# A change to a kernel

A Trainium2 kernel in raw Bass. Each change is traced through the code before it is run; then its result is given, and at the end why.

## The inputs

From the reference program:

~~~python
kernel_name = 'mk_seq_postln_d2_jaxref_r8_8f329f'
~~~

The reference program's inputs, by name, type and shape:

~~~text
L0_attn_x: float32 [2, 1024, 256]
L0_attn_w_qkv: float32 [256, 768]
L0_attn_w_out: float32 [256, 256]
L0_attn_ln_scale: float32 [16]
L0_attn_ln_bias: float32 [16]
L0_ffn_gate_w: float32 [2, 256]
L0_ffn_w_gate: float32 [2, 1024, 256]
L0_ffn_w_up: float32 [2, 1024, 256]
L0_ffn_w_down: float32 [2, 256, 1024]
L1_attn_Wq: float32 [256, 256]
L1_attn_bq: float32 [256]
L1_attn_Wk: float32 [256, 256]
L1_attn_bk: float32 [256]
L1_attn_Wv: float32 [256, 256]
L1_attn_bv: float32 [256]
L1_attn_Wo: float32 [256, 256]
L1_attn_bo: float32 [256]
L1_ffn_gate_w: float32 [256, 32]
L1_ffn_wg: float32 [32, 256, 96]
L1_ffn_wu: float32 [32, 256, 96]
L1_ffn_wd: float32 [32, 96, 256]
L1_ffn_sg: float32 [256, 192]
L1_ffn_su: float32 [256, 192]
L1_ffn_sd: float32 [192, 256]
~~~

## The kernel

This version passes the check below. Parts that the changes do not touch are left out, as marked.

~~~python
from contextlib import ExitStack
from itertools import count, zip_longest
import numpy as np
import concourse.bass as bass
from concourse import mybir
F32 = mybir.dt.float32
F32R = mybir.dt.float32r
BF16 = mybir.dt.bfloat16
I32 = mybir.dt.int32
ALU = mybir.AluOpType
ACT = mybir.ActivationFunctionType
X_AXIS = mybir.AxisListType.X
# ... lines 13 to 51 left out
class Signal:
    def __init__(self, sem, engine, step=1):
        self.sem, self.engine, self.step, self.at, self.sent = sem, engine, step, {}, 0
    def event(self, *name):
        if name not in self.at:
            self.at[name] = (len(self.at) + 1) * self.step
        return (self, *name)
# ... lines 59 to 74 left out
        slot = self.at
# ... lines 76 to 79 left out
class Attention:
    def __init__(self, layer, heads, softmax, buf, brief):
        self.layer, self.heads, self.softmax = layer, heads, softmax
        self.d = d = CH // heads
        self.rows = 32 if softmax else 64
# ... lines 85 to 105 left out
        if softmax:
# ... lines 107 to 118 left out
    def out_bank(self, c):
        return (7 if self.softmax else 6 + c) * BANK
# ... lines 121 to 124 left out
    def v_of(self, b):
        return self.late_v if self.softmax and b else self.v
# ... lines 127 to 130 left out
class SortedExperts:
    KEPT = (
        ("gw", [P, KB, 2]), ("gw_hi", [P, KB, 2], F32R), ("gw_lo", [P, KB, 2], F32R), ("logits", [P, TILES, 2]),
        ("top", [P, TILES]), ("prob", [P, TILES, 2]), ("chosen", [P, 2, TILES], BF16), ("coef", [P, BATCH, TILES]),
        ("ones_row", [P, TILES]), ("count", [P, 2, TILES]), ("upto", [P, 2, TILES]), ("place", [P, 2, TILES]),
# ... lines 136 to 138 left out
    def __init__(self, layer, kept, brief, first_xs):
# ... lines 140 to 143 left out
        (self.gw, self.gw_hi, self.gw_lo, self.logits, self.top, self.prob, self.chosen, self.coef, self.ones,
         self.count, self.upto, self.place, self.where, self.firsts, self.which, self.blank) = kept
# ... lines 146 to 202 left out
        self.back = [backs[:, i * TOP_K * CH:(i + 1) * TOP_K * CH].rearrange("p (k c) -> p k c", k=TOP_K) for i in range(2)]
    def by_expert(self, which, n):
        return self.ranks[:, which, 0:MANY * n].rearrange("p (e t) -> p e t", e=MANY)
    def by_chunk(self, n):
        return self.ranks[:, 0, 0:MANY * n]
    def by_tile(self, n):
        return self.ranks[:, 0, 0:MANY * n].rearrange("p (t e) -> p t e", e=MANY)
    def slot(self, n):
        return self.rest[:].rearrange("p t e -> p (t e)")[:, 0:MANY * n].rearrange("p (t e) -> p t e", e=MANY)
    def more(self, n):
        return self.rest[:].rearrange("p t e -> p (t e)")[:, 0:MANY * n].rearrange("p (e n) -> p e n", e=MANY)
    def all_weights(self, buf):
        self.w = buf("sp_w", [P, MANY, PER_EXPERT])
    def last_buffers(self, buf):
        late = buf("sp_back", [P, TILES, TOP_K, CH])
        self.back += [late[:, t] for t in range(TILES)]
MAX_PLANS = {
    3: ((3, 0, 4, 0),),
    0: ((0, 0, 1, 0), (2, 0, 3, 1)),
    1: ((5, 0, 2, 2), (1, 0, 2, 0)),
    4: ((4, 1, 5, 0),),
    5: ((5, 2, 6, 0),),
    6: ((6, 3, 7, 0),),
    7: ((7, 4, 8, 0),),
    8: ((7, 0, 4, 0),),
    9: ((4, 0, 2, 0), (6, 0, 3, 1)),
}
FIRST_PLANS, LATER_PLANS = (3, 0, 1), (8, 9, 4, 5, 6, 7)
PLAN_OF_STEP = (3, 0, 1, 8, 9, None, 4, 5, 6, 7)
MAX_BANK = 4
def key_steps(c):
# ... lines 234 to 239 stand in the diff
def first_query(c, key):
    return max(key - 4 * c, 0) * P
def weigh_parts(c, step):
    keys, _ = key_steps(c)[step]
    if len(keys) == 2:
        return [[(key, first_query(c, key), QCH, at)] for key, at in reversed(keys)]
    key, at = keys[0]
    q0 = first_query(c, key)
    mid = (q0 + QCH) // 2
    return [[(key, q0, mid, at)], [(key, mid, QCH, at + mid - q0)]]
def cut_places(A, g, t0, t1, which, half, slot):
    rows, slot = (A.q_rows, slot) if which == 0 else (A.k_rows, 0)
    hd = slice(g * A.group * A.d, (g + 1) * A.group * A.d)
    src = A.qk[:, t0:t1, which, hd].rearrange("p t (h e) -> p t h e", h=A.group)
    def put(at):
        return A.pieces(rows, slot)[:, t0:t1, :, at * A.d:(at + 1) * A.d]
    return put, src, rows, (((0, 1), (0, 2))[which][half], (2, 1)[which])
def products(pe, dst, lhs, rhs, last=True):
    terms = []
    for (lh, ll), (rh, rl) in zip(lhs, rhs):
        terms += [(lh, rh), (lh, rl), (ll, rh)]
    for i, (a, c) in enumerate(terms):
        inst = pe.matmul(dst, a, c, start=i == 0, stop=last and i == len(terms) - 1)
    return inst
def copy_on_pool(eng, out, in_):
    return eng.tensor_scalar(out, in_, 1.0, 0.0, ALU.mult, ALU.add)
def build_program(nc, ins, out):
    ctx = ExitStack()
    with ctx:
        def sb(name, shape, dt=F32, stack=ctx):
            return stack.enter_context(nc.sbuf_tensor(name, shape, dt))
        def signal(name, engine, step=1):
            return Signal(ctx.enter_context(nc.semaphore(name)), engine, step)
        psum = ctx.enter_context(nc.psum_tensor("psum", [P, 8 * BANK], F32))
        def pair_of_banks(slot, n=1024):
# ... lines 275 to 325 left out
        def loading(name):
            if name not in loaded:
                loaded[name] = signal(f"loaded_{name}", "DMA", DMA)
            return loaded[name].event()
# ... lines 330 to 357 left out
        raised = signal("raised", "DVE")
# ... lines 359 to 369 left out
        masks_set, clear = dve_set.event("masks"), [cleared.event(n) for n in range(2 * BATCH)][-1]
        def walk(work_of):
            latest = {}
            def do(unit, **what):
                if unit in work_of:
                    work_of[unit](**what)
            def mark(sig, *name):
                latest[sig.engine] = sig.event(*name)
                return latest[sig.engine]
            def fence():
                return tuple(latest.values())
            norm_count = count()
# ... lines 382 to 406 left out
            def plan_norm(g, by_sqrt=True):
                names = [("ln", g, next(norm_count), i) for i in range(5)]
                def moments():
# ... lines 410 to 413 left out
                    do("norm_moments", g=g, names=names, ready=ready, by_sqrt=by_sqrt)
# ... lines 415 to 437 left out
            def plan_attention(A, start, late=(), during=None, tail=(), amid=None):
                tail = list(tail)
                L, poly = A.layer, not A.softmax
# ... lines 441 to 445 left out
                if A.softmax:
# ... lines 447 to 465 left out
                qt_ring = (Ring(2), Ring(2)) if A.softmax else (Ring(4),)
                k_turned = [(), ()]
                if A.softmax:
# ... lines 469 to 473 left out
                def norm():
                    for part in plan_norm(norms_due.pop(0)):
# ... lines 476 to 480 left out
                for b in range(BATCH):
# ... lines 482 to 484 left out
                    def project(t):
# ... lines 486 to 491 left out
                        if A.softmax:
# ... lines 493 to 495 left out
                        if A.softmax:
# ... lines 497 to 526 left out
                    def cut_parts(g, t0=0, t1=TILES, hurry=False):
# ... lines 528 to 532 left out
                        def step(which, half):
# ... lines 534 to 539 left out
                            else:
                                done[-1].append(copy)
                                if poly:
# ... lines 543 to 566 left out
                    def turn_k(g, t0=0, t1=TILES):
# ... lines 568 to 573 left out
                        if poly and t1 == TILES:
# ... lines 575 to 588 left out
                    def max_places(g, plan, h0):
                        q_slot, _, q_ready = qt_at[g]
                        k_slot, _, k_ready = kt_at[g]
                        cut_before = (max_done["cut", g - 2],) if ("cut", g - 2) in max_done else ()
                        taken = [singles.take() for _ in range(2)]
                        gone = mark(max_scored, b, g, plan, h0)
                        for i, (slot, _) in enumerate(taken):
                            max_done[g] = mark(max_known, b, g, plan, h0 + i)
                            singles.give(slot, max_done[g])
                        if (plan, h0) == (LATER_PLANS[-1], 0):
                            qt_ring[0].give(q_slot, gone)
                        return dict(g=g, plan=plan, h0=h0, banks=tuple(MAX_BANK + slot for slot, _ in taken),
                                    free=tuple(free for _, free in taken), q_slot=q_slot, k_slot=k_slot,
                                    rows_ready=(*q_ready, *k_ready, *cut_before))
                    def max_unit(g, unit):
                        do("max_unit", A=A, b=b, before=before, maxima=max_places(g, *unit))
                    def cut_max(g, half):
                        if half:
                            max_done[g] = mark(max_known, b, g, "both")
                        mark(pool_cut, "max", b, g, half, 0)
                        max_done["cut", g] = mark(pool_cut, "max", b, g, half)
                        do("cut_max", A=A, b=b, g=g, half=half, slot=group[g][0], known=max_done[g])
                    def turn_max(g, half):
                        slot = group[g][0]
                        pair, pair_free = pairs.take()
                        gone = mark(turned, "max", b, g, half)
                        if half:
                            q_ring.give(slot, gone)
                        else:
                            qt_at["max", g] = (*qt_ring[1].take(), [])
                        q_slot, q_free, q_ready = qt_at["max", g]
                        q_out = mark(act_copied, "max", b, g, half)
                        pairs.give(pair, q_out)
                        q_ready.append(q_out)
# ... lines 623 to 630 stand in the diff
                        first, closes, oc, oc_free = n == 0, n == len(key_steps(c)) - 1, None, ()
                        bank_free = o_free[c] if first else ()
                        done = mark(weighed, L, b, quad, c, step, None)
                        probs_ring.give(slot, done)
                        if closes:
                            if c == 0:
                                o_turn[quad] = (*oc_ring.take(), [])
                            oc, oc_free = o_turn[quad][0:2]
                            o_out = mark(act_copied, "o", L, b, quad, c)
                            o_turn[quad][2].append(o_out)
                            o_free[c] = (o_out,)
                        do("weigh", A=A, b=b, quad=quad, c=c, step=step, part=None, slot=slot,
                           waits=(*ready, *bank_free), first=first, closes=closes, oc=oc, oc_free=oc_free)
                    def weigh_due(n):
                        for entry in [e for e in due if n - e[5] >= WEIGHTS_AHEAD + (e[2] >= 4 * e[1])]:
                            weigh(entry)
                    def weights(quad, c, step, maxima=((), ())):
                        keys, w = key_steps(c)[step]
                        p_slot, p_free = probs_ring.take()
                        ready = []
                        for h0 in (0, 2):
                            slot, slot_free = pairs.take()
                            if A.softmax:
                                q_slot, _, q_ready = qt_at["max", quad]
                                q_slot, q_ready, g = 2 + q_slot, (q_ready[c],), quad
                            else:
                                g = 2 * quad + h0 // 2
                                q_slot, _, q_ready = qt_at[g]
                            k_slot, _, k_ready = kt_at[g]
                            gone = mark(scored, L, b, quad, c, step, h0)
                            done = mark(exped, L, b, quad, c, step, h0)
                            pairs.give(slot, done)
                            on_act = (c, step, h0) in RAISED_ON_ACT
                            if on_act:
# ... lines 665 to 670 stand in the diff
                                qt_ring[-1].give(q_slot % 2 if A.softmax else q_slot, gone)
                            units = maxima[h0 // 2]
                            do("scores", A=A, b=b, quad=quad, c=c, step=step, h0=h0, p_slot=p_slot, p_free=p_free,
                               slot=slot, slot_free=slot_free, q_slot=q_slot, k_slot=k_slot,
                               rows_ready=(*q_ready, *k_ready), qk_done=tuple(qk_done), on_act=on_act,
# ... lines 676 to 681 stand in the diff
                            for key, _ in keys:
                                masked = mark(pool_raised, L, b, quad, c, step, "masked", key)
                            do("mask_weights", A=A, b=b, quad=quad, c=c, step=step, p_slot=p_slot, ready=tuple(ready))
                            ready = [masked]
                        n = next(steps_done)
                        due.append((quad, c, step, p_slot, tuple(ready), n))
                        weigh_due(n)
                    def normalize(quad, t0=0, t1=TILES):
                        for entry in [e for e in due if e[0] == quad and e[1] * 4 < t1]:
                            weigh(entry)
                        oc, _, o_ready = o_turn[quad]
                        pair, pair_free = pairs.take()
                        gone = mark(turned, "o", L, b, quad, t0)
                        if t1 == TILES:
                            oc_ring.give(oc, gone)
                        mark(normalized, L, b, quad, t0, "reciprocal")
                        done = mark(normalized, L, b, quad, t0)
                        pairs.give(pair, done)
                        do("normalize", A=A, b=b, quad=quad, t0=t0, t1=t1, oc=oc, o_ready=tuple(o_ready), pair=pair,
                           pair_free=pair_free, before=(*before, *late))
                        return done
                    out_turned = {}
                    def turn_out(c, ready):
                        cols = slice(c * 512, (c + 1) * 512)
                        out_turned[c] = plan_to_channels(("ao", L, b, c), [A.ao[:, 4 * c + i, :] for i in range(4)],
                                                         A.xt_hi[:, :, cols], A.xt_lo[:, :, cols], (ready,),
                                                         (latest["PE"],))
                    def project_out(c):
                        slot, slot_free = pairs.take()
                        g = 2 * b + c
                        mark(projected, L, b, "out", c)
                        done = mark(added, L, g)
                        pairs.give(slot, done)
                        do("project_out", A=A, b=b, c=c, slot=slot, slot_free=slot_free, turned_out=out_turned[c],
# ... lines 716 to 718 left out
                    def first_max(plan):
                        for unit in max_units((plan,)):
                            max_unit(0, unit)
                    for t in range(TILES + 2):
                        parts = [project(t)] if t < TILES else []
                        if poly:
# ... lines 725 to 728 left out
                        if tail:
                            tail.pop(0)()
                        if poly and t == HALF + 3:
# ... lines 732 to 734 left out
                        if A.softmax and t == HALF + 1:
                            cut(0, 0, HALF, hurry=True)
                            turn(0, 0, HALF)
                        if A.softmax and HALF + 1 < t < TILES:
                            first_max(FIRST_PLANS[t - HALF - 2])
                    if A.softmax:
# ... lines 741 to 746 left out
                    while tail:
                        tail.pop(0)()
                    for quad in range(A.quads):
# ... lines 750 to 752 left out
                        if quad:
                            between.append((3, lambda q=quad - 1: normalize(q)))
# ... lines 755 to 759 left out
                        if A.softmax:
# ... lines 761 to 765 left out
                            else:
                                for n, unit in enumerate(max_units(LATER_PLANS)):
                                    beside[n // 2].append((0, *unit))
                                for n, unit in enumerate(max_units()):
                                    beside[6 + (n // 2 if n < 8 else n - 4)].append((1, *unit))
# ... lines 771 to 787 left out
                        if quad == A.quads - 1:
                            half_done = []
                            between.append((8, lambda q=quad: half_done.append(normalize(q, 0, HALF))))
                            between.append((9, lambda: turn_out(0, half_done[0])))
                            between.append((10, lambda: project_out(0)))
                            if A.softmax and b == BATCH - 1:
                                between.append((9.9, norm))
                        between.sort(key=lambda p: p[0])
                        for n, (c, step) in enumerate(MIXED_STEPS if quad else FIRST_STEPS):
                            half_steps = weights(quad, c, step, beside[2 * n:2 * n + 2])
                            for at in (n, n + 0.5) if A.softmax else (n, n):
                                while between and between[0][0] <= at:
                                    between.pop(0)[1]()
                                next(half_steps, None)
# ... lines 802 to 806 left out
                    turn_out(1, normalize(A.quads - 1, HALF, TILES))
                    if b + 1 < BATCH:
                        first_chunk = x_to_channels(b + 1, 0, (latest["PE"],))
# ... lines 810 to 812 left out
                    project_out(1)
# ... lines 814 to 816 left out
            def plan_second_attention(A, start, late, w_ready, during, tail, amid):
# ... lines 818 to 838 left out
                def norm():
                    for part in plan_norm(norms_due.pop(0), False):
# ... lines 841 to 912 left out
                def max_places(G, plan, h0):
# ... lines 914 to 924 left out
                    return dict(b=b, g=g, plan=plan, h0=h0, banks=tuple(MAX_BANK + slot for slot, _ in taken),
                                free=tuple(free for _, free in taken), q_slot=q_slot, k_slot=k_slot,
                                rows_ready=(*q_ready, *k_ready, *cut_before))
                def max_unit(G, unit):
                    do("max_unit", A=A, before=start, maxima=max_places(G, *unit))
# ... lines 930 to 958 left out
                def weigh():
                    G, c, step, part, slot, ready = due.pop(0)
# ... lines 961 to 977 left out
                def weigh_due(half):
                    while due and len(due) > 2 * WEIGHTS_AHEAD - 1 - half + 2 * (due[0][1:4] == (0, 0, 0)):
                        weigh()
                def weights(G, c, step, maxima):
                    b, quad = divmod(G, quads)
                    keys, _ = key_steps(c)[step]
                    p_slot, p_free = probs_ring.take()
                    ready = []
                    for h0 in (0, 2):
# ... lines 987 to 999 left out
                        do("scores", A=A, b=b, quad=quad, c=c, step=step, h0=h0, p_slot=p_slot, p_free=p_free, slot=slot,
                           slot_free=slot_free, q_slot=2 + q_slot, k_slot=k_slot, rows_ready=(q_ready[c], *k_ready),
                           qk_done=(), on_act=False, before=start, maxima=max_places(*units[0]) if units else None)
                        for unit in units[1:]:
                            max_unit(unit[0], unit[1:])
# ... lines 1005 to 1007 left out
                    if keys[0][0] >= 4 * c:
                        for key, _ in keys:
                            masked = mark(pool_raised, L, b, quad, c, step, "masked", key)
                        do("mask_weights", A=A, b=b, quad=quad, c=c, step=step, p_slot=p_slot, ready=tuple(ready))
                        ready = [masked]
                    due.extend((G, c, step, part, p_slot, tuple(ready)) for part in range(2))
                def normalize(G, t0=0, t1=TILES):
                    b, quad = divmod(G, quads)
                    while due and due[0][0] == G and due[0][1] * 4 < t1:
# ... lines 1017 to 1025 left out
                    do("normalize", A=A, b=b, quad=quad, t0=t0, t1=t1, oc=oc, o_ready=tuple(o_ready), pair=pair,
# ... lines 1027 to 1029 left out
                def turn_out(b, c, k):
                    cols = slice(c * 512, (c + 1) * 512)
                    out_turned[b, c] = plan_half_to_channels(("ao", L, b, c), k, [A.ao[:, 4 * c + i, :] for i in range(4)],
                                                             A.xt_hi[:, :, cols], A.xt_lo[:, :, cols], (half_done[b, c],),
                                                             (latest["PE"],))
                def project_out(b, c):
# ... lines 1036 to 1040 left out
                    do("project_out", A=A, b=b, c=c, slot=slot, slot_free=slot_free, turned_out=out_turned[b, c],
# ... lines 1042 to 1044 left out
                def normalize_half(b, c):
                    half_done[b, c] = normalize((b + 1) * quads - 1, c * HALF, c * HALF + HALF)
                def bring_x(b, c):
                    xt_done[b, c] = x_to_channels(b, c, (latest["PE"],) if b else start)
                def bring_half_x(b, c, k):
                    cols = slice(c * 512, (c + 1) * 512)
                    xt_done[b, c] = plan_half_to_channels(("x", L, b, c), k, [x[:, b * TILES + 4 * c + i, :] for i in range(4)],
                                                          A.xt_hi[:, :, cols], A.xt_lo[:, :, cols], x_ready[2 * b + c],
                                                          (latest["PE"],))
# ... lines 1054 to 1068 left out
                for unit in units[0:2]:
                    max_unit(0, unit)
                cut(0, HALF, TILES, hurry=True)
                roots[0]()
                for unit in units[2:4]:
                    max_unit(0, unit)
                turn(0, HALF, TILES)
                for unit in units[4:6]:
                    max_unit(0, unit)
# ... lines 1078 to 1083 left out
                for G in range(last + 1):
# ... lines 1085 to 1087 left out
                    if G == 0:
                        for n, unit in enumerate(max_units(LATER_PLANS)):
                            beside[n // 2].append((0, *unit))
                        for n, unit in enumerate(max_units()):
                            beside[6 + (n // 2 if n < 8 else n - 4)].append((1, *unit))
# ... lines 1093 to 1105 left out
                    if quad:
                        between.append((2.5, lambda: normalize(G - 1)))
                    elif b:
                        between += [(1, lambda: normalize_half(0, 1)), (2, lambda: turn_out(0, 1, 0)), (2.8, lambda: turn_out(0, 1, 1)),
                                    (3.8, lambda: project_out(0, 1)),
# ... lines 1111 to 1118 left out
                    if quad == quads - 1:
                        between += [(5, lambda: normalize_half(1, 0)), (5.8, lambda: turn_out(1, 0, 0)), (6.2, lambda: turn_out(1, 0, 1)),
                                    (7, lambda: project_out(1, 0)),
                                    (7.1, lambda: early.extend(plan_norm(norms_due.pop(0)))), (7.5, lambda: early[0]()),
                                    (9, lambda: early[1]()), (9.1, lambda: early[2]())] if b else [
                                    (5.5, lambda: normalize_half(0, 0)), (6.8, lambda: turn_out(0, 0, 0)), (7.6, lambda: turn_out(0, 0, 1)), (8.5, lambda: project_out(0, 0))]
                    between.sort(key=lambda p: p[0])
                    for n, (c, step) in enumerate((c, step) for c in range(SEQ // QCH) for step in range(len(key_steps(c)))):
                        half_steps = weights(G, c, step, beside[2 * n:2 * n + 2])
                        for at in (n, n + 0.5):
                            while between and between[0][0] <= at:
                                between.pop(0)[1]()
                            next(half_steps, None)
# ... lines 1132 to 1134 left out
                next(ending)
                for _ in range(2):
                    weigh()
                next(ending)
                while due:
                    weigh()
                normalize_half(1, 1)
                next(ending)
# ... lines 1143 to 1145 left out
                next(ending)
                project_out(1, 1)
                laid_anew = fence()
                return laid_anew, unwound, [part for g in norms_due for part in plan_norm(g)]
            def plan_sorted_setup():
                loading(f"gw{sl}")
                mark(pool_set, "sorted", sl)
                for n in range(2 * BATCH):
                    cleared.event(n)
# ... lines 1155 to 1158 left out
            def plan_piece(i, free, on_pool):
                name, half, e = PIECES[i]
                box = {}
                def bring():
                    slot, slot_free = piece_ring.take()
                    box["slot"], box["in"] = slot, piece_in[slot].event(i)
# ... lines 1165 to 1174 left out
            def plan_route(b, hi, lo, free, take, give, by_expert, by_expert_free, turned_back):
# ... lines 1176 to 1204 left out
                def rank():
                    at, banks_free = take(1)
                    mark(hidden, sl, "rank", b)
                    mark(routed, sl, b, "count")
# ... lines 1209 to 1216 left out
                def scatter(t0):
                    for t in range(t0, t0 + 2):
                        scattered[b].event(t)
# ... lines 1220 to 1224 left out
            def bring_sorted(b, g, free):
                slot, slot_free = xs_ring.take()
                groups_in[b, g] = (slot, sorted_in[slot].event(b, g))
                do("bring_sorted", b=b, g=g, slot=slot, free=(*slot_free, *free))
            def during_attention(b, quad):
# ... lines 1230 to 1240 left out
                if quad == 2:
                    first = (latest["PE"],)
# ... lines 1243 to 1246 left out
                brief_free = (latest["PE"],)
# ... lines 1248 to 1258 left out
            def plan_sorted(start, norms):
# ... lines 1260 to 1317 left out
                def down(b, i, half, slot):
# ... lines 1319 to 1324 left out
                    if half:
# ... lines 1326 to 1329 left out
                        y_gone[y_slot] = y_stored[y_slot].event(b, i)
# ... lines 1331 to 1337 left out
                def gather(b, t0):
                    for t in range(t0, t0 + 2):
                        gathered[t].event(b)
# ... lines 1341 to 1371 left out
                for n, where in enumerate(order):
                    for part in extra.get(n, ()):
                        part()
                    if turns and order[min(n + 2, len(order) - 1)][0:2] == (turns[0][0], turns[0][1] * GROUP):
                        turn_group(*turns.pop(0))
# ... lines 1377 to 1383 left out
                    for _ in range(2):
                        if work and n >= 3:
                            work.pop(0)()
# ... lines 1387 to 1393 left out
                while work:
                    work.pop(0)()
# ... lines 1396 to 1413 left out
            def plan_many_route(part, dst, free):
# ... lines 1415 to 1460 left out
                def counts(take, give):
                    at, banks_free = take()
                    mark(hidden, ml, "rank", part)
                    mark(routed, ml, part, "count")
# ... lines 1465 to 1511 left out
                def scatter(first, n, after):
                    for i in range(first, first + n):
                        scattered[b].event("many", i)
                    do("many_scatter", part=part, first=first, n=n, after=after)
                return dict(turn=[lambda take, give, t=t: turn(t, take, give) for t in range(t0, t0 + n, 2)], logits=logits, by_token=by_token,
                            score=score, scores=(shares, best, others), pick=pick, picks=(own, share, rows_of), rank=rank, counts=counts,
                            ranks=(tiles_of, bases, ranked), slots=slots, slot_parts=(places, slots_of), go_on=go_on, experts=experts,
                            scatter_singly=[lambda i=i: scatter(i, 1, () if part else (latest["PE"],))
                                            for i in range(t0 * TOP_K, (t0 + n) * TOP_K)])
            def bring_experts(n, free):
                experts_in[n].event()
                do("bring_experts", n=n, free=free)
            pair_ring, pair_at = Ring(4), {}
            def bring_pair(p, free=()):
                slot, slot_free = pair_ring.take()
                pair_at[p] = (slot, pair_in[slot].event(p))
                do("bring_pair", p=p, slot=slot, free=(*slot_free, *free))
            def during_second(b, quad):
# ... lines 1530 to 1540 left out
                if quad == 2:
                    first = (latest["PE"],)
# ... lines 1543 to 1545 left out
                    return [(0.5 + 1.2 * n, part) for n, part in enumerate(parts)] + [(8.2, second_route[0]["scores"][0])]
                route = second_route[0]
                singly = route["scatter_singly"]
                if quad == 3:
                    (_, best, others), (own, share, rows_of) = route["scores"], route["picks"]
# ... lines 1551 to 1557 left out
                if quad == 6:
                    def bring_early():
                        early_free = (latest["PE"], latest["POOL"])
# ... lines 1561 to 1571 left out
                def bring():
                    brief_free = (latest["PE"],)
# ... lines 1574 to 1582 left out
                def turn_third(t):
                    if t == 0:
                        third = (latest["PE"],)
# ... lines 1586 to 1650 left out
            def plan_sparse(start, unwound, norms):
# ... lines 1652 to 1762 left out
                def pair_down(p):
# ... lines 1764 to 1773 left out
                    for n in range(2):
                        last_landed[y_slot] = landed[y_slot].event(p, n)
# ... lines 1776 to 1784 left out
                def bring_back(t, free):
                    slot, slot_free = back_ring.take() if t < TILES else (2 + t - TILES, ())
                    back_at[t] = (slot, back_in[slot].event(t))
# ... lines 1788 to 1803 left out
                def store(c):
                    do("store", c=c, ready=x_ready[c])
                    stored.event(c)
# ... lines 1807 to 1863 left out
        def scored_view(A, c, step, h0, p_slot, slot):
            w = key_steps(c)[step][1]
            view = pair_of_banks(slot).rearrange("p (h n) -> p h n", h=2)[:, :, 0:w]
            return view, A.probs[:, p_slot, h0:h0 + 2, 0:w]
# ... lines 1868 to 1883 left out
        def _(sync):
# ... lines 1885 to 1903 left out
            def attention_setup(A, start):
# ... lines 1905 to 1909 left out
                if not A.softmax:
# ... lines 1911 to 1987 left out
            walk(dict(begin=begin, attention_weights=attention_weights, attention_setup=attention_setup,
# ... lines 1989 to 1993 left out
        def _(pe):
# ... lines 1995 to 2006 left out
            def project(A, b, t, slot, slot_free, xt_done, w_ready, **_):
# ... lines 2008 to 2013 left out
                for k in range(KB):
                    for a, w in ((A.xt_hi, A.w_hi), (A.xt_hi, A.w_lo), (A.xt_lo, A.w_hi)):
                        opens = k == 0 and a is A.xt_hi and w is A.w_hi
                        closes = k == KB - 1 and a is A.xt_lo and not A.softmax
# ... lines 2018 to 2020 left out
                if A.softmax:
# ... lines 2022 to 2066 left out
            def scores(A, b, quad, c, step, h0, slot, slot_free, q_slot, k_slot, rows_ready, maxima, **_):
# ... lines 2068 to 2103 left out
            def normalize(A, b, quad, t0, t1, oc, o_ready, pair, pair_free, **_):
# ... lines 2105 to 2108 left out
            def project_out(A, b, c, slot, slot_free, turned_out, wo_ready, **_):
# ... lines 2110 to 2114 left out
                for i in range(4):
                    dst = psum[:, base + i * CH:base + (i + 1) * CH]
                    tk = slice((4 * c + i) * P, (4 * c + i + 1) * P)
                    inst = products(pe, dst, [(A.xt_hi[:, k, tk], A.xt_lo[:, k, tk]) for k in range(KB)],
                                    [(A.wo_hi[:, k, :], A.wo_lo[:, k, :]) for k in range(KB)], last=not A.softmax)
                    if A.softmax:
# ... lines 2121 to 2309 left out
            walk(dict(to_channels=to_channels, project=project, turn_q=turn_q, turn_k=turn_k, max_unit=max_unit, turn_max=turn_max, scores=scores,
                     keep_busy=keep_busy, weigh=weigh, normalize=normalize, project_out=project_out, sort_logits=sort_logits,
# ... lines 2312 to 2317 left out
        def _(act):
# ... lines 2319 to 2334 left out
            def project(A, b, t, slot, before, u_free, on_pool=False, **_):
# ... lines 2336 to 2338 left out
                q.wait_ge(pool_set, "late v" if A.softmax and b else "v", A.layer)
# ... lines 2340 to 2356 left out
            def cut(A, g, t0, t1, hurry, which, half, slot, name, waits):
# ... lines 2358 to 2363 left out
                if half and not A.softmax:
# ... lines 2365 to 2384 left out
            def scores(A, b, quad, c, step, h0, p_slot, p_free, slot, qk_done, on_act, **_):
                view, dst = scored_view(A, c, step, h0, p_slot, slot)
# ... lines 2387 to 2389 left out
                if A.softmax:
# ... lines 2391 to 2395 left out
                if on_act:
                    q.wait_ge(exped, A.layer, b, quad, c, step, h0)
                    act.activation(dst, dst, ACT.Square
                                   ).then_inc(exped.by(A.layer, b, quad, c, step, h0, "raised"), 1)
# ... lines 2400 to 2496 left out
            walk(dict(weights_cut=weights_cut, to_channels=to_channels, project=project, head_centre=head_centre,
                     head_root=head_root, cut=cut, turn_q=turn_q, turn_k=turn_k, turn_max=turn_max, scores=scores, piece_high=piece_high,
# ... lines 2499 to 2503 left out
        def _(dve):
# ... lines 2505 to 2512 left out
            def attention_setup(A, start):
                if not A.softmax:
# ... lines 2515 to 2530 left out
            def project(A, b, t, slot, before, u_free, on_pool=False, **_):
# ... lines 2532 to 2549 left out
                if A.softmax:
# ... lines 2551 to 2599 left out
            def cut(A, g, t0, t1, hurry, which, half, slot, name, waits):
# ... lines 2601 to 2606 left out
                                      ).then_inc(dve_cut.by(*name, 1), 1)
                elif A.softmax and which == 0:
                    for e in waits:
                        q.wait_ge(*e)
                    dve.memset(A.pieces(A.q_rows, slot)[:, t0:t1, :, 3 * A.d:3 * A.d + 2].bitcast(F32), 0.0
                               ).then_inc(dve_cut.by(*name, 2), 1)
            def max_unit(A, before, maxima):
                b, g, plan, h0, banks = [maxima[name] for name in ("b", "g", "plan", "h0", "banks")]
                parts = MAX_PLANS[plan]
                for e in before:
                    q.wait_ge(*e)
                for i in range(2):
                    q.wait_ge(max_scored, b, g, plan, h0 + i)
                    bank = psum[:, banks[i] * BANK:(banks[i] + 1) * BANK]
                    for tile, k0, k1, at in parts:
                        cols = 1 if (tile, at) in ((0, 0), (4, 0)) and len(parts) == 2 else k1 - k0
                        last = k1 == tile + 1
                        dst = A.neg_max[:, g % 2, 0 if last else 1, tile, h0 + i:h0 + i + 1]
                        src = bank[:, at * P:(at + cols) * P]
                        if last:
                            q.wait_ge(dve_set, "causal")
                            inst = dve.tensor_tensor_reduce(src, src, causal_bf[:, (4 - cols) * P:4 * P],
                                                            -1.0, -MASKED, ALU.add, ALU.min, dst)
                        else:
                            inst = dve.tensor_reduce(dst, src, X_AXIS, ALU.max, negate=True)
                    inst.then_inc(max_known.by(b, g, plan, h0 + i), 1)
            def cut_max(A, b, g, half, **_):
                if half:
                    nm = A.neg_max[:, g % 2, 0, HALF:TILES, :]
                    q.wait_ge(max_known, b, g, LATER_PLANS[-1], 1)
                    dve.tensor_tensor(nm, nm, A.neg_max[:, g % 2, 1, HALF:TILES, :], ALU.min
                                      ).then_inc(max_known.by(b, g, "both"), 1)
# ... lines 2639 to 2646 stand in the diff
            def normalize(A, b, quad, t0, t1, pair, before, **_):
                d, n = A.d, t1 - t0
                o = pair_of_banks(pair, n * P).rearrange("p (t h e) -> p t h e", t=n, h=4)
                rcp = A.o_rcp[:, quad % 2, t0:t1].unsqueeze(3)
                q.wait_ge(turned, "o", A.layer, b, quad, t0)
                for e in before:
                    q.wait_ge(*e)
                dve.reciprocal(rcp, o[:, :, :, d:d + 1]).then_inc(normalized.by(A.layer, b, quad, t0, "reciprocal"), 1)
                q.wait_ge(normalized, A.layer, b, quad, t0, "reciprocal")
                dst = A.ao[:, t0:t1, quad * 4 * d:(quad + 1) * 4 * d].rearrange("p t (h e) -> p t h e", h=4)
                dve.tensor_tensor(dst, o[:, :, :, 0:d], rcp.to_broadcast([P, n, 4, d]), ALU.mult
                                  ).then_inc(normalized.by(A.layer, b, quad, t0), 1)
            def project_out(A, b, c, slot, x_before, **_):
                g = 2 * b + c
                xs = x[:, 4 * g:4 * g + 4, :]
                q.wait_ge(projected, A.layer, b, "out", c)
                for e in x_before:
                    q.wait_ge(*e)
                dve.tensor_tensor(xs, pair_of_banks(slot).rearrange("p (t n) -> p t n", t=4), xs, ALU.add
                                  ).then_inc(added.by(A.layer, g), 1)
            def norm_moments(g, names, ready, by_sqrt):
                t0, t1 = 4 * g, 4 * g + 4
                for e in ready:
                    q.wait_ge(*e)
                for t in range(t0, t1):
                    inst = dve.bn_stats(ln_stats[:, t, :], x[:, t, :])
                inst.then_inc(normed.by(*names[0]), 1)
                q.wait_ge(normed, *names[0])
                for t in range(t0, t1):
                    inst = dve.bn_aggr(ln_mean_var[:, t, :], ln_stats[:, t, :])
                inst.then_inc(normed.by(*names[1]), 1)
                q.wait_ge(normed, *names[1])
# ... lines 2679 to 2764 left out
            def many_counts(part, at, **_):
# ... lines 2766 to 2769 left out
                dve.tensor_copy(M.by_expert(0, tiles), psum[:, at + n:at + 2 * n].rearrange("p (t e) -> p e t", e=MANY)
                                ).then_inc(routed.by(ml, part, "count"), 1)
                dve.tensor_copy(M.score[:, 0:tiles, 0:MANY], psum[:, at:at + n].rearrange("p (t e) -> p t e", e=MANY)
                                ).then_inc(routed.by(ml, part, "within"), 1)
            def many_tiles(part):
# ... lines 2775 to 2781 left out
                q.wait_ge(routed, ml, part, "count")
# ... lines 2783 to 2816 left out
            def many_ranked(part):
                tiles = PARTS[part][2]
                count, upto = M.by_expert(0, tiles), M.by_expert(1, tiles)
                q.wait_ge(routed, ml, part, "for over")
                dve.tensor_tensor(count, upto, count, ALU.subtract).then_inc(routed.by(ml, part, "before"), 1)
                q.wait_ge(routed, ml, part, "before")
                dve.tensor_tensor(M.slot(tiles), M.score[:, 0:tiles, 0:MANY], count.rearrange("p e t -> p t e"), ALU.add
# ... lines 2824 to 2841 left out
                dve.tensor_tensor(slot, slot, M.mask[:, 0:n, :], ALU.mult).then_inc(routed.by(ml, part, "slot"), 1)
# ... lines 2843 to 3000 left out
            def sort_rank(b, at, **_):
# ... lines 3002 to 3004 left out
                dve.tensor_copy(S.count[:], psum[:, at + 2 * TILES:at + 4 * TILES].rearrange("p (e t) -> p e t", e=2)
                                ).then_inc(routed.by(sl, b, "count"), 1)
                dve.tensor_copy(S.place[:], rank).then_inc(routed.by(sl, b, "within"), 1)
                q.wait_ge(routed, sl, b, "count")
                for e in range(2):
                    dve.tensor_tensor_scan(S.upto[:, e, :], S.ones[:], S.count[:, e, :], 0.0, ALU.mult, ALU.add
                                           ).then_inc(routed.by(sl, b, "upto", e), 1)
                q.wait_ge(routed, sl, b, "within")
                dve.tensor_tensor(S.place[:], S.place[:], S.count[:], ALU.subtract).then_inc(routed.by(sl, b, "less own"), 1)
# ... lines 3014 to 3028 left out
                                  pair_of_banks(pair, KB * GROUP * P).rearrange("p (k n) -> p k n", k=KB),
                                  S.xt_hi[:, x_slot].bitcast(F32), ALU.subtract).then_inc(dve_cut.by("group", b, g), 1)
            def sorted_gates(b, i, half, slot, h_slot, h_free, **_):
                q.wait_ge(silued, sl, b, i, half)
                q.wait_ge(hidden, sl, b, i, half, "up")
                for e in h_free:
                    q.wait_ge(*e)
                dve.tensor_tensor(S.hid[:, h_slot, :], psum[:, (2 * slot + 1) * BANK:(2 * slot + 2) * BANK],
                                  S.silu[:, h_slot, :], ALU.mult).then_inc(multiplied.by(sl, b, i, half), 1)
            def turn_hidden(b, i, half, bank, slot, free, **_):
                q.wait_ge(act_cut, "hidden", b, i, half)
                for e in free:
                    q.wait_ge(*e)
                dve.tensor_tensor(S.ht_lo[:, slot, :], psum[:, (4 + bank) * BANK:(5 + bank) * BANK],
                                  S.ht_hi[:, slot, :].bitcast(F32), ALU.subtract
                                  ).then_inc(dve_cut.by("hidden", b, i, half), 1)
            def sorted_down(b, i, half, bank, out, **_):
                if out is None:
                    return
                y_slot, _ = out
                q.wait_ge(act_copied, sl, "y", b, i)
                dve.tensor_tensor(S.y[:, y_slot, :], psum[:, (6 + bank) * BANK:(6 + bank) * BANK + CH],
                                  S.y[:, y_slot, :], ALU.add).then_inc(added.by(sl, "y", b, i), 1)
            def combine(b, c, x_before):
                for e in x_before:
                    q.wait_ge(*e)
                for t in range(4 * c, 4 * c + 4):
                    q.wait_ge(gathered[t], b)
                    xs = x[:, b * TILES + t, :]
                    inst = dve.scalar_tensor_tensor(xs, S.y_back[:, t, :], S.coef[:, b, t:t + 1], xs, ALU.mult, ALU.add)
                inst.then_inc(added.by(sl, "back", 2 * b + c), 1)
            walk(dict(begin=begin, attention_setup=attention_setup, weights_cut=weights_cut, to_channels=to_channels,
                     project=project, rope_sum=rope_sum, head_mean=head_mean, head_centre=head_centre, head_spread=head_spread,
                     head_root=head_root, head_scale=head_scale, cut=cut, max_unit=max_unit, cut_max=cut_max,
                     scores=scores, normalize=normalize, project_out=project_out, norm_moments=norm_moments,
                     norm_newton=norm_newton, norm_scale=norm_scale, many_setup=many_setup, many_by_token=many_by_token, piece_low=piece_low,
                     sort_by_token=sort_by_token, sort_choose=sort_choose, sort_rank=sort_rank, turn_group=turn_group,
                     sorted_gates=sorted_gates, turn_hidden=turn_hidden, sorted_down=sorted_down, combine=combine,
                     many_shares=many_shares, many_best=many_best, many_others=many_others, many_own=many_own, many_share=many_share, many_rows=many_rows, many_places=many_places, many_ranked=many_ranked, many_counts=many_counts, many_tiles=many_tiles,
                     many_bases=many_bases, many_slots=many_slots,
                     many_which=many_which, many_go_on=many_go_on, turn_pair=turn_pair, pair_gates=pair_gates,
                     turn_pair_hidden=turn_pair_hidden, shared_mult=shared_mult, shared_add=shared_add,
                     add_back=add_back))
        @block.gpsimd
        def _(pool):
            q = Queue(pool)
            def copy(dst, src):
                return copy_on_pool(pool, dst, src)
            def attention_setup(A, start, **_):
                L = A.layer
                for e in start:
                    q.wait_ge(*e)
                pool.memset(A.v[:], 1.0).then_inc(pool_set.by("v", L), 1)
                pool.memset(A.q_rows[:].bitcast(F32), 0.0).then_inc(pool_set.by("q", L), 1)
                pool.memset(A.k_rows[:].bitcast(F32), 0.0).then_inc(pool_set.by("k", L), 1)
                if A.softmax:
                    q.wait_ge(pool_set, "k", L)
                    pool.memset(A.pieces(A.k_rows, 0)[:, :, :, 3 * A.d:3 * A.d + 2].bitcast(F32), 1.0
                                ).then_inc(pool_set.by("k ones", L), 1)
                src = stage[:, KB * 3 * CH:KB * 4 * CH]
                hi = A.wo_hi[:, :, :].rearrange("p k n -> p (k n)")
                q.wait_ge(loaded[f"wo{L}"])
                copy(hi, src).then_inc(pool_cut.by("wo hi", L), 1)
                q.wait_ge(pool_cut, "wo hi", L)
                pool.tensor_tensor(A.wo_lo[:, :, :].rearrange("p k n -> p (k n)"), src, hi.bitcast(F32), ALU.subtract
                                   ).then_inc(pool_cut.by("wo", L), 1)
                if A.softmax:
                    q.wait_ge(pool_cut, "wo", L)
                    q.wait_ge(dve_cut, "w", L)
                    pool.memset(A.late_v, 1.0).then_inc(pool_set.by("late v", L), 1)
# ... lines 3099 to 3153 left out
            def cut(A, g, t0, t1, hurry, which, half, slot, name, waits):
# ... lines 3155 to 3165 left out
                elif not A.softmax:
# ... lines 3167 to 3214 left out
            def mask_weights(A, b, quad, c, step, p_slot, ready):
                for e in ready:
                    q.wait_ge(*e)
                for key, at in key_steps(c)[step][0]:
                    dst = A.probs[:, p_slot, :, at:at + P]
# ... lines 3220 to 3286 left out
            walk(dict(attention_setup=attention_setup, bias_setup=bias_setup, project=project, head_scale=head_scale, cut=cut,
# ... lines 3288 to 3355 left out
~~~

## The check

Each version is built for the chip and then run in the instruction-level simulator with its race detector on. The run must end, and the outputs must be finite and agree with the reference within bounds. A version can fail by a data race, a semaphore race, a deadlock, NaN or inf, wrong values, a read of memory that it has not written, or a refusal by the build. The simulator fills memory that was never written with NaN and refuses most reads of bytes that still belong to an earlier tile.

## Change 1, to the kernel above

~~~diff
--- before.py
+++ after.py
@@ -234,6 +234,7 @@
     d = 4 * c
     return [([(key, 0)], QCH) for key in range(d + 1)] + [([(d + 3, 3 * P), (d + 1, 0)], QCH), ([(d + 2, 0)], 2 * P)]
 FIRST_STEPS = ((0, 0), (0, 1), (0, 2), (1, 0), (1, 4), (1, 1), (1, 5), (1, 2), (1, 6), (1, 3))
+SQUARED_LATER = 3
 RAISED_ON_ACT = ((1, 1, 2), (1, 2, 2), (1, 3, 0))
 MIXED_STEPS = ((0, 0), (1, 0), (0, 1), (0, 2), (1, 1), (1, 4), (1, 5), (1, 2), (1, 6), (1, 3))
 CUT_PLACES = (((2.5, 3, 3.5, 4, 5, 7.5), (4.5, 5, 7.6, 7.7, 8, 9.9)), ((0, 1, 2, 2.0, 4, 6.5), (4, 4.5, 6.6, 6.7, 7.5, 9.5)))
@@ -623,8 +624,16 @@
                         do("turn_max", A=A, b=b, g=g, half=half, slot=slot, pair=pair, pair_free=pair_free, q_slot=q_slot,
                            q_free=q_free, before=before)
                     due, o_turn, chunk_weighed, steps_done = [], {}, {}, count()
+                    to_raise, halves_scored = [], count()
+                    def raise_scored(before):
+                        while to_raise and to_raise[0][0] < before:
+                            _, unit = to_raise.pop(0)
+                            do("raise_weights", A=A, b=b, **unit)
+                            latest[raised.engine] = raised.event(L, b, *(unit[name] for name in ("quad", "c", "step", "h0")))
                     def weigh(entry):
                         quad, c, step, slot, ready, _ = entry
+                        while any(unit["p_slot"] == slot for _, unit in to_raise):
+                            raise_scored(to_raise[0][0] + 1)
                         due.remove(entry)
                         n = chunk_weighed.setdefault((quad, c), 0)
                         chunk_weighed[quad, c] = n + 1
@@ -665,6 +674,7 @@
                                 done = mark(exped, L, b, quad, c, step, h0, "raised")
                             elif poly:
                                 done = mark(raised, L, b, quad, c, step, h0)
+                            half_step = next(halves_scored)
                             ready.append(done)
                             if c == 1 and step == len(key_steps(c)) - 1 and (poly or h0):
                                 kt_ring.give(k_slot, gone)
@@ -676,6 +686,9 @@
                                before=before, maxima=max_places(*units[0]) if units else None)
                             for unit in units[1:]:
                                 max_unit(unit[0], unit[1:])
+                            if poly and not on_act:
+                                to_raise.append((half_step, dict(quad=quad, c=c, step=step, h0=h0, p_slot=p_slot, slot=slot)))
+                            raise_scored(half_step + 1 - SQUARED_LATER)
                             if h0 == 0:
                                 yield
                         if keys[0][0] >= 4 * c and poly:
@@ -2639,8 +2652,7 @@
             def scores(A, b, quad, c, step, h0, p_slot, slot, on_act, before, maxima, **_):
                 if maxima:
                     max_unit(A, before, maxima)
-                if A.softmax or on_act:
-                    return
+            def raise_weights(A, b, quad, c, step, h0, p_slot, slot):
                 view, dst = scored_view(A, c, step, h0, p_slot, slot)
                 q.wait_ge(exped, A.layer, b, quad, c, step, h0)
                 dve.tensor_tensor(dst, dst, dst, ALU.mult).then_inc(raised.by(A.layer, b, quad, c, step, h0), 1)
~~~

### Trace

1. Hunks in order.
 - Hunk 1 adds the constant `SQUARED_LATER = 3`.
 - Hunk 2 adds the list `to_raise`, the counter `halves_scored` and the function `raise_scored`, which calls `do("raise_weights", ...)` and sets `latest["DVE"]`. It also makes `weigh` flush the units that share its probs slot.
 - Hunk 3 numbers each half step.
 - Hunk 4 queues a unit when `poly and not on_act`, then calls `raise_scored(half_step + 1 - SQUARED_LATER)`.
 - Hunk 5, in the DVE block, ends `scores` after its `max_unit` and moves the squaring of `A.probs[:, p_slot, h0:h0+2, 0:w]` with its `raised` increment into a new function `raise_weights`.
 - The semaphores involved are `exped` and `raised`. No PSUM bank, buffer or shape changes.

2. Delay, first trips of a polynomial layer, b = 0, quad 0. `FIRST_STEPS[0]` is (0, 0).
 - h0 = 0 is half step 0 and its unit is appended. `raise_scored(-2)` takes nothing, because 0 < -2 is false.
 - h0 = 2 is half step 1, with `raise_scored(-1)`: nothing.
 - Half step 2 gives `raise_scored(0)`: nothing.
 - Half step 3 gives `raise_scored(1)`, which pops unit 0.
 
 Each unit is therefore emitted three half steps late, unless `weigh` flushes it first.

3. Does the late order upset the numbering of `raised`? `mark(raised, ...)` allots values in scoring order, and `to_raise` is popped from the front in that same order. The units on ACT use `exped` "raised" and enter neither sequence. The values 1, 2, 3 would be reached in order, and `raised.event(...)` inside `raise_scored` finds a name already allotted. The numbering is consistent.

4. Can a unit be left over at the end, or be weighed before its squaring is planned? `weigh` loops `while any(unit["p_slot"] == slot ...)` before the PE work is planned. `normalize` weighs every entry still due for its quad in the chunks before its `t1`. A probs slot is handed back only in `weigh`, through `probs_ring.give(slot, done)`, so no slot is reused with a squaring outstanding. In the plan this closes.

5. Does the planned unit become an instruction? The deciding code is `do`:
 `if unit in work_of: work_of[unit](**what)`.
 An engine runs a unit only if the dictionary passed to its `walk` has that key; otherwise the unit is silently dropped. Before the change the squaring was the tail of `scores`, which the DVE dictionary carries as `scores=scores`. Now it is under the name "raise_weights".

6. The DVE call is printed whole, from `walk(dict(begin=begin, attention_setup=attention_setup, weights_cut=weights_cut, ...` to `add_back=add_back))`. Its attention entries read `cut=cut, max_unit=max_unit, cut_max=cut_max, scores=scores, normalize=normalize, project_out=project_out`. There is no `raise_weights=raise_weights`, and no hunk touches that call. The function is defined in the DVE block and nobody calls it: `do` looks in the dictionary, not in the local names. The dictionaries of PE, ACT and Pool are untouched as well, and the function belongs to the DVE block. No engine emits the squaring.

7. Does anything else increment `raised`? The only printed increment is `.then_inc(raised.by(A.layer, b, quad, c, step, h0), 1)`, inside `raise_weights`. ACT's square increments `exped.by(..., "raised")`, another semaphore, and only for the three places in `RAISED_ON_ACT`. The printed code leaves `raised` at 0.

8. Who waits on it? In `weights`, a polynomial half step not on ACT sets `done = mark(raised, L, b, quad, c, step, h0)` and does `ready.append(done)`.
 - For (0, 0): `keys[0][0] >= 4 * c` is 0 >= 0, and poly holds, so `mask_weights` is planned with both `raised` events, values 1 and 2.
 - Pool runs `for e in ready: q.wait_ge(*e)`. The wait for value 1 is not met, since the semaphore stays 0.
 - Pool then never increments `pool_raised` for "masked", and `ready = [masked]` goes to `weigh` on PE, whose first weighing of that slot waits for it.
 - A middle trip such as (1, 0) has key 0 and 4 * c = 4, so it is unmasked: `weigh` receives its two `raised` events directly and would stop PE by itself.
 - The last trip, (1, 3), has h0 = 0 on ACT, but its h0 = 2 still waits on `raised`.

9. Is the wait possibly elided? `Signal.event` gives a positive value from the allotment alone, whether or not the instruction was emitted. The body of `Queue.wait_ge` is left out. It could skip waits already known to be met, but value 1 of a semaphore never incremented cannot be known to be met by an earlier wait. The rest of `Signal` is also left out, so a check of allotted against sent counts cannot be read.

10. What follows the stall? PE stops in its in-order stream at a weighing, and ACT then waits for PE, at the latest through `p_free` on `weighed` once the probs ring is full. DVE's `normalize` waits on `turned` from PE. The outputs depend on all of these, so the run cannot end. The hanging-kernel guidance of the Trainium skill ("Debugging Trainium Hangs") names this shape: an unsatisfiable semaphore wait. No unsquared weights reach an output, because their reader never starts.

11. Remaining places. The squaring's operands, once emitted, would be the former ones, in SBUF on DVE and after `exped`. `mask_weights` is planned ahead of its squaring without a flush, so a DVE unit in the delay window that needs later Pool work could form a cycle. Those between-places for the polynomial layer are left out, and step 6 makes the question moot. Softmax layers queue nothing, and their DVE `scores` still runs only `max_unit`.

12. Weighing. The missing registration of `raise_weights` leaves `raised` at 0 while Pool, and then PE, wait for 1 and above. This holds on every schedule, from the first polynomial step. No race or wrong value is met earlier in the printed code. The forecast is a hang; a left-out builder-side count check is the only visible way to a different label.

Verdict before the run: it deadlocks (chance of passing: 2 in 100).

### Result

The version deadlocked.

~~~text
DeadlockException: Deadlock detected!
simulate(): machine quiescent with 52 timeline(s) still parked — deadlock:
  core 0 I-14847: parked on SemWait { wait: SyncWait { sync_type: semaphore, id: 157, ant_name: Some("scored"), wait_mode: sem_ge_imm, wait_value: Some(9), wait_reg: None }, receive_overhead_ns: 8 }
  core 0 I-17565: parked on SemWait { wait: SyncWait { sync_type: semaphore, id: 154, ant_name: Some("turned"), wait_mode: sem_ge_imm, wait_value: Some(15), wait_reg: None }, receive_overhead_ns: 7 }
[cut]
~~~

## Trying a fix

Step 6 found this: DVE's `walk` dictionary lacks `raise_weights`. The message, cut, shows the stall of step 10: waits for `scored` 9 and `turned` 15, PE likely stopped behind an unfinished weighing. The repair registers the function in DVE's dictionary, leaving the delay intact.

~~~diff
--- before.py
+++ after.py
@@ -3073,5 +3073,5 @@
                      project=project, rope_sum=rope_sum, head_mean=head_mean, head_centre=head_centre, head_spread=head_spread,
                      head_root=head_root, head_scale=head_scale, cut=cut, max_unit=max_unit, cut_max=cut_max,
-                     scores=scores, normalize=normalize, project_out=project_out, norm_moments=norm_moments,
+                     scores=scores, raise_weights=raise_weights, normalize=normalize, project_out=project_out, norm_moments=norm_moments,
                      norm_newton=norm_newton, norm_scale=norm_scale, many_setup=many_setup, many_by_token=many_by_token, piece_low=piece_low,
                      sort_by_token=sort_by_token, sort_choose=sort_choose, sort_rank=sort_rank, turn_group=turn_group,
~~~

With the key present, `do` emits every queued squaring on DVE, in the order in which `raised` was numbered, and `weigh` flushes its slot first. The new risk is step 11's: `mask_weights` enters Pool's stream before its delayed squarings, so a DVE unit between them that needs later Pool work would close a cycle. Cuts and weight pieces planned there are partly left out. No printed line shows such a need, so a pass is more likely. Chance of passing: 80 in 100.

The patched version passed the check.

The pass confirms that the missing key was the fault and that the delayed squarings close no cycle in this schedule; the patched version was not run on a chip. The patch cures the fault: the squaring and its increment are emitted again, with no wait beyond the squaring's own on `exped`, and the delay stays whole. The forecast's risk in partly left-out cuts and weight pieces did not show.

## Why change 1 failed

The deciding rule is in `walk`: `if unit in work_of: work_of[unit](**what)` drops an unknown unit without an error, while `mark` and `event` still hand out values to wait for. Before the change, the squaring was the tail of DVE's `scores`, whose key the dictionary held. On a chip the same wait would have no increment and the kernel would hang (not run).

The trace in hindsight. The forecast of a deadlock was right, and for the real cause. Steps 5 and 6 decided it and hold: `do` looks only in the dictionary, and DVE's lacked the new key. Steps 7 and 8 carried it to Pool and PE.

Step 10's "once the probs ring is full" rests on a ring size that is left out, and neither of the two waits that the cut message prints is on `weighed`, so the message does not show ACT stopped there; step 9 left the bodies of `wait_ge` and the rest of `Signal` open. The result settles that no builder check on event counts came first. Step 11's doubt, that `mask_weights` is planned ahead of its squaring and might close a cycle, is settled for this check by the patched version: it keeps that order and passes. The numbering argued in step 3 passes with it.

To carry over. When work moves from one planned unit to a new one in a kernel that dispatches by name and skips unknown names, check that the engine's dictionary holds the new key, and list the waits on every increment that moved with it.
